# A change to a kernel

A Trainium2 kernel in raw Bass. Each change is traced through the code before it is run; then its result is given, and at the end why.

## The inputs

From the reference program:

~~~python
kernel_name = 'mk_adaln_d2_jaxref_r4_fc2bb1'
~~~

The reference program's inputs, by name, type and shape:

~~~text
L0_attn_x: float32 [4, 1024, 256]
L0_attn_wq_w: float32 [256, 256]
L0_attn_wq_b: float32 [256]
L0_attn_wk_w: float32 [256, 256]
L0_attn_wk_b: float32 [256]
L0_attn_wv_w: float32 [256, 256]
L0_attn_wv_b: float32 [256]
L0_attn_wo_w: float32 [256, 256]
L0_attn_wo_b: float32 [256]
L0_attn_qn_w: float32 [16]
L0_attn_kn_w: float32 [16]
L0_ffn_gate_v: float32 [8, 256]
L0_ffn_gate_g: float32 [8]
L0_ffn_gate_b: float32 [8]
L0_ffn_w1_v: float32 [8, 1024, 256]
L0_ffn_w1_g: float32 [8, 1024]
L0_ffn_b1: float32 [8, 1024]
L0_ffn_w2_v: float32 [8, 256, 1024]
L0_ffn_w2_g: float32 [8, 256]
L0_ffn_b2: float32 [8, 256]
L0_c: float32 [4, 256]
L0_wmod: float32 [256, 1536]
L1_attn_Wqkv: float32 [256, 768]
L1_attn_bqkv: float32 [768]
L1_attn_Wproj: float32 [256, 256]
L1_attn_bproj: float32 [256]
L1_ffn_ln_g: float32 [256]
L1_ffn_ln_b: float32 [256]
L1_ffn_rW: float32 [256, 8]
L1_ffn_rb: float32 [8]
L1_ffn_W1: float32 [8, 256, 512]
L1_ffn_b1: float32 [8, 512]
L1_ffn_W2: float32 [8, 512, 256]
L1_ffn_b2: float32 [8, 256]
L1_c: float32 [4, 256]
L1_wmod: float32 [256, 1536]
~~~

## The kernel

This version passes the check below. Parts that the changes do not touch are left out, as marked.

~~~python
from contextlib import ExitStack
import numpy as np
import concourse.bass as bass
from concourse import mybir
ACT = mybir.ActivationFunctionType
ALU = mybir.AluOpType
AX = mybir.AxisListType
F32 = mybir.dt.float32
BF16 = mybir.dt.bfloat16
F16 = mybir.dt.float16
U32 = mybir.dt.uint32
I32 = mybir.dt.int32
P = 128
B, L, D = 4, 1024, 256
LAYERS = 2
N_TOK = B * L
TILES = N_TOK // P
TPB = L // P
DC = D // P
HEADS, HD = 16, 16
HG = 4
STEPS = B * HEADS // HG
WINDOW = 64
EXPERTS = 8
ROWS = 256
XT = 2 * N_TOK // ROWS + EXPERTS - 1
META = 8
# ... lines 28 to 33 stand in the diff
GROUP = 64
QK_SCALE = 16.0
AUG = 4096.0
QK = 4
HALF = 512
HT = HALF // P
def constants():
    r = np.arange(P)
    out = {}
    out["c_ident"] = np.eye(P, dtype=np.float32)
    out["c_heads"] = (r[:, None] // HD == r[None, :] // HD).astype(np.float32)
    out["c_swap"] = ((r[:, None] ^ 1) == r[None, :]).astype(np.float32)
    q, k = r[:, None], r[None, :]
    causal = np.where(k <= q, 0.0, NEG).astype(np.float32)
    out["c_causal"] = causal
    prev = np.where(q - (k - P) < WINDOW, 0.0, NEG)
    diag = np.where((k <= q) & (q - k < WINDOW), 0.0, NEG)
    out["c_window"] = np.concatenate([prev, diag], 1).astype(np.float32)
    out["c_iota"] = np.tile(np.arange(64, dtype=np.float32), (P, 1))
    out["c_before"] = (r[:, None] < r[None, :]).astype(np.float32)
    inv = (1.0 / np.float32(10000.0) ** (np.arange(0, HD, 2, dtype=np.float32) / np.float32(HD))).astype(np.float32)
    ang = (np.arange(L, dtype=np.float32)[None, :] * inv[(r % HD) // 2][:, None]).astype(np.float32)
    sign = np.where(r % 2 == 0, -1.0, 1.0).astype(np.float32)[:, None]
    out["c_rope"] = (QK_SCALE * np.stack([np.cos(ang), np.sin(ang) * sign], 1)).astype(np.float32)
    meta = np.zeros((P, TILES, 4), np.float32)
    meta[:, :, 0] = np.arange(TILES)[None, :] * P + r[:, None]
    meta[:, :, 1] = np.arange(TILES)[None, :] // TPB
    out["c_meta"] = meta.reshape(P, TILES * 4)
    null = np.zeros((P, 2, 4), np.float32)
# ... lines 63 to 74 left out
class Program:
# ... lines 76 to 78 left out
    def sb(self, ctx, name, shape, dt=F32):
        return ctx.enter_context(self.nc.sbuf_tensor(name, shape, dt))
    def ps(self, ctx, name, shape, dt=F32):
        return ctx.enter_context(self.nc.psum_tensor(name, shape, dt))
    def sem(self, ctx, name):
        handle = ctx.enter_context(self.nc.semaphore(name))
        ctx.callback(lambda: self.nc.gpsimd.sem_clear(handle))
        return handle
# ... lines 87 to 97 left out
    def resident(self, ctx):
        self.x = self.sb(ctx, "x_res", [P, TILES, D])
        self.ident = self.sb(ctx, "ident", [P, P])
        self.ident_bf = self.sb(ctx, "ident_bf", [P, P], BF16)
        self.ident_h = self.sb(ctx, "ident_h", [P, P], F16)
        self.causal = self.sb(ctx, "causal", [P, P], BF16)
        self.window = self.sb(ctx, "window", [P, 2 * P], BF16)
# ... lines 105 to 116 left out
    def setup(self):
        nc, d = self.nc, self.dram
        with ExitStack() as ctx:
# ... lines 120 to 142 left out
            with nc.Block() as block:
# ... lines 144 to 163 left out
                def _(pool):
                    pool.memset(spare[:, :, :], 0.0).then_inc(spare_set, 1)
                    pool.wait_ge(const_in, 48)
                    pool.tensor_copy(self.ident_bf[:, :], self.ident[:, :]).then_inc(cast, 1)
                    pool.tensor_copy(self.ident_h[:, :], self.ident[:, :]).then_inc(cast, 1)
                    pool.tensor_copy(self.causal[:, :], stage[:, 0:P]).then_inc(cast, 1)
                    pool.tensor_copy(self.window[:, :], stage[:, P:3 * P]).then_inc(cast, 1)
# ... lines 171 to 175 left out
                def _(dve):
                    dve.wait_ge(sig, 1)
                    nc.vector.tensor_tensor(sT[:, :, :, :], cT[:, :, :, :], sgm[:, :, :, :], ALU.mult).then_inc(silu, 1)
                    for l in range(2):
# ... lines 180 to 184 left out
                        nc.vector.tensor_scalar(mod_row[:, l, 3, :], kind[:, 4, :], 1.0, None, ALU.add).then_inc(row_ready, 1)
# ... lines 186 to 188 left out
                        nc.vector.tensor_scalar(s, s, -1.0, None, ALU.add).then_inc(gate_ch, 1)
# ... lines 190 to 193 left out
                    for l in range(2):
                        dve.wait_ge(col_mm, l + 1)
                        cols = pcol[:, l, 0:12 * B].rearrange("p (m b) -> p m b", b=B)
                        nc.vector.tensor_copy(self.mod_col[:, l, :, :], cols).then_inc(mod_ch, 1)
                        dve.wait_ge(mod_ch, 2 * l + 1)
                        ca = self.mod_col[:, l, :, :].rearrange("p (g six) b -> p g six b", six=6)[:, :, 2:4, :]
                        nc.vector.tensor_scalar(ca, ca, 1.0, None, ALU.add).then_inc(mod_ch, 1)
                @block.tensor
                def _(pe):
# ... lines 203 to 209 left out
                    for l in range(2):
                        pe.wait_ge(mod_ready, l + 1)
                        for m in range(12):
                            tr = nc.tensor.transpose(pcol[:, l, m * B:(m + 1) * B], mod[:, l, m * P:(m + 1) * P], self.ident[0:B, 0:B])
                        tr.then_inc(col_mm, 1)
    def project(self, layer):
        nc, d = self.nc, self.dram
        rope = layer == 1
        with ExitStack() as ctx:
# ... lines 219 to 235 left out
            hT = sb("hT", [P, 2, DC, HALF])
            raw = sb("raw", [P, 2, HALF]) if not rope else None
            u = sb("u", [P, 4, HALF])
            side = sb("side", [P, 2, HALF])
            rn = sb("rn", [P, 2, HALF]) if rope else sb("rn", [P, 4, HT * HEADS_CH])
            wide = sb("wide", [P, HALF]) if not rope else None
            un = sb("un", [P, 4, HALF])
            part = sb("part", [P, 4, 2, HALF], F16)
# ... lines 244 to 271 left out
            with nc.Block() as block:
                @block.sync
                def _(sp):
# ... lines 275 to 279 left out
                    with nc.allow_non_contiguous_dma(reason="bias and norm columns"):
# ... lines 281 to 287 left out
                        else:
                            for j, n in enumerate("qkv"):
                                sp.dma_start(w[:, :, j * D:(j + 1) * D], d[f"L0_attn_w{n}_wT"].rearrange("(c p) n -> p c n", p=P)).then_inc(w_in, 16)
                            for j, n in enumerate("qk"):
# ... lines 292 to 300 left out
                    def slot(b, k):
# ... lines 302 to 308 left out
                        if at := unit(b, k, LAST):
                            n, q = UNITS * at[0] + at[1], at[1]
                            sp.wait_ge(lo_ready, n + 1)
                            sp.dma_start(pd[:, q % QK, :, bass.ds((2 * at[0] + q // QK) * HALF, HALF)], part[:, q % 4, :, :]).then_inc(part_out[q % 4], 16)
# ... lines 313 to 318 left out
                def _(pool):
# ... lines 320 to 323 left out
                    def slot(b, k):
# ... lines 325 to 330 left out
                        if rope and (at := unit(b, k, 1)):
# ... lines 332 to 336 left out
                            nc.gpsimd.tensor_tensor(side[:, q % 2, :], u[:, q % 4, :], cs[:, 0, half * HALF:(half + 1) * HALF], ALU.mult).then_inc(side_ready, 1)
                        if at := unit(b, k, LAST):
                            n, q = UNITS * at[0] + at[1], at[1]
                            pool.wait_ge(hi_ready, n + 1)
                            nc.gpsimd.tensor_tensor(part[:, q % 4, 1, :], un[:, q % 4, :], part[:, q % 4, 0, :], ALU.subtract).then_inc(lo_ready, 1)
                    run(pool, slot)
                @block.vector
                def _(dve):
# ... lines 345 to 349 left out
                    def slot(b, k):
# ... lines 351 to 364 left out
                        if at := unit(b, k, 1):
# ... lines 366 to 370 left out
                            nc.vector.tensor_tensor(vt[:, half, t, :, 0:HD], pv[:, q % 2, 0:D].rearrange("p (h e) -> p h e", e=HD),
                                                    bv[:, :].rearrange("p (h e) -> p h e", e=HD), ALU.add).then_inc(v_ready, 1)
# ... lines 373 to 377 left out
                        if norm:
                            n, q = UNITS * norm[0] + norm[1], norm[1]
                            dve.wait_ge(stats_ready, n + 1)
                            dve.sem_inc(stats_seen, 1)
                            nc.vector.bn_aggr(mv[:, q % 4, :], stats[:, q % 2, :]).then_inc(mv_ready, 1)
                        if at := unit(b, k, 2):
# ... lines 384 to 388 left out
                            else:
                                nc.vector.tensor_tensor(rn[:, q % 2, :], pax[:, q % 2, :], cs[:, 1, half * HALF:(half + 1) * HALF], ALU.mult).then_inc(mean_ready, 1)
# ... lines 391 to 398 left out
                        if rope and (at := unit(b, k, 2)):
# ... lines 400 to 404 left out
                            nc.vector.tensor_tensor(un[:, q % 4, :], side[:, q % 2, :], rn[:, q % 2, :], ALU.add).then_inc(un_ready, 1)
# ... lines 406 to 414 left out
                def _(act):
                    act.wait_ge(w_in, constants_in)
                    act.wait_ge(vt_set, 3)
                    def slot(b, k):
                        if not rope and (at := unit(b, k, 4)):
# ... lines 420 to 423 left out
                            nc.scalar.activation(wide[:, :].rearrange("p (g e) -> p g e", e=HD), rn[:, q % 4, :].unsqueeze(2).broadcast_to([P, HT * HEADS_CH, HD]),
# ... lines 425 to 460 left out
                        if at := unit(b, k, HIGH):
# ... lines 462 to 466 left out
                            nc.scalar.activation(part[:, q % 4, 0, :], un[:, q % 4, :], ACT.Copy).then_inc(hi_ready, 1)
                    run(act, slot)
                @block.tensor
                def _(pe):
                    pe.wait_ge(w_in, constants_in)
                    def slot(b, k):
                        if at := unit(b, k, 2 - AHEAD):
# ... lines 474 to 477 left out
                            for c in range(DC):
                                tr = nc.tensor.transpose(ptr[:, q % 2, c * P:(c + 1) * P], xn[:, q % 4, c * P:(c + 1) * P], self.ident[:, :])
                            tr.then_inc(tr_done, 1)
# ... lines 481 to 513 left out
                        if not rope and (at := unit(b, k, 4)):
# ... lines 515 to 518 left out
                            for t in range(HT):
                                mm = nc.tensor.matmul(pax[:, 1, t * P:(t + 1) * P], wide[:, t * P:(t + 1) * P], self.ident[:, :], start=True, stop=True)
                            mm.then_inc(spread_done, 1)
                    run(pe, slot)
    def max_units(self, layer):
        out = []
        for i in range(TPB):
            if layer == 0:
                for h0 in (0, 2):
                    out.append((i, (h0, h0 + 1), max(0, i * P - WINDOW), (i + 1) * P, 0))
                continue
            n = (i + 1) * P
            for heads in ([(0, 1)] if n <= HALF // 2 else [(0,), (1,)]):
                for part in range(1 if n <= HALF else 2):
                    for h0 in (0, 2):
                        out.append((i, tuple(h0 + h for h in heads), part * HALF, min(n, HALF * part + HALF), part))
        return out
    def exp_units(self, layer):
        out = []
        for c in range(2):
            unit = []
            for j in range(TPB):
                lo, hi = j * P, (L if layer else (j + 1) * P + WINDOW)
                lo, hi = max(lo, HALF * c), min(hi, HALF * c + HALF)
                if lo < hi:
                    unit.append((j, lo - HALF * c, hi - HALF * c))
            out.append(unit)
        return out
    def attend(self, layer):
        nc = self.nc
        with ExitStack() as ctx:
            T = f"a{layer}_"
            SETS = 4
            NPB = 4
            sb = lambda n, s, t=F32: self.sb(ctx, T + n, s, t)
            sem = lambda n: self.sem(ctx, T + n)
            Ks = [sb(f"Ks{i}", [GROUP + KAUG, HG // 2, L], F16) for i in range(SETS)]
            Qs = [sb(f"Qs{i}", [GROUP + KAUG, HG // 2, L], F16) for i in range(SETS)]
            V4 = [sb(f"V4{i}", [P, TPB, HG, 2 * HD]) for i in range(SETS)]
            probs = sb("probs", [P, NPB, HG, HALF])
            mx = sb("mx", [P, 2, 2, HG, TPB])
            nmr = sb("nmr", [P, HG * TPB])
            nms = sb("nms", [P, 2, HG * TPB], F16)
# ... lines 562 to 567 stand in the diff
            pacc = self.ps(ctx, T + "pacc", [P, 512])
            aug_in = sem("aug_in")
            kq_in = [sem(f"kq_in{i}") for i in range(SETS)]
            max_in = [sem(f"max_in{i}") for i in range(SETS)]
# ... lines 572 to 577 stand in the diff
            NM = len(maxu)
            halves = self.exp_units(layer)
            expu, of_v = [], []
            for c in range(2):
                for k, (j, q0, q1) in enumerate(halves[c]):
                    per = 2 if q1 - q0 <= HALF // 2 else 1
                    heads = (0, 2) if per == 2 else (0, 2, 1, 3)
                    of_v.append(range(len(expu), len(expu) + len(heads)))
                    expu += [(c, k, j, q0, q1, h, per) for h in heads]
            NE = len(expu)
            NV = len(of_v)
            E0 = len(halves[0])
            assert SETS * NV % NPB == 0
            cuts = []
            for v in range(NV):
                c, k, j, q0, q1, _, _ = expu[of_v[v][0]]
                off, parts = c * HALF + q0 - j * P, []
                if off == 0:
                    parts.append((q0, q0 + P, True))
                if layer == 0:
                    parts.append((q0 + max(0, WINDOW - off), q1, False))
                cuts.append((off, parts))
            cut_v = [v for v in range(NV) if cuts[v][1]]
            NC = len(cut_v)
            twice_v = [v for v in range(NV) if len(cuts[v][1]) == 2]
            LATE = 2
            seq = []
            for v in range(NV):
                seq += [("st", u) for u in of_v[v][::2]]
                seq.append(("pv", v - LATE))
                if v == LATE:
                    seq.append(("oT", 1))
                if v == E0 + LATE:
                    seq.append(("oT", 0))
            NP = NM // 2
            EARLY = round(NP * (0.45 if layer else 0.6))
# ... lines 614 to 620 stand in the diff
            for item in seq:
                plan.append(item)
                if item[0] != "st":
                    continue
                act_sum += act_cost(item[1])
                while m < NP and (dve_sum + dve_cost[m] / 2) * act_all <= act_sum * dve_all:
                    plan.append(("max", order[m]) if m < NP - EARLY else ("early", order[m]))
                    dve_sum += dve_cost[m]
                    m += 1
                    if m == NP - EARLY:
                        plan.append(("nm", 0))
                        nm_at = act_sum
                if nm_at is not None and act_sum > nm_at + TURN * act_all:
                    plan.append(("nmT", 0))
                    nm_at = None
            assert m == NP and ("nmT", 0) in plan
            copy_at = 2 * sum(kind == "st" for kind, _ in plan[:plan.index(("nmT", 0))]) - 1
            ring_s, ring_m = [], []
            for kind, a in plan:
                if kind == "st":
                    ring_s += [("st", a), ("st", a + 1)]
                elif kind == "nmT":
                    ring_s.append(("nmT", 0))
                elif kind in ("max", "early"):
                    ring_m += [(kind, 2 * a), (kind, 2 * a + 1)]
                elif kind == "oT":
                    ring_m.append(("oT", a))
            RS, RM = len(ring_s), len(ring_m)
# ... lines 649 to 656 left out
                g = par * length + at
                n = next(n for n in range(1, 2 * banks) if ring[g - n] == ring[g])
                return (0, at - n) if n <= at else (1, at - n + length)
            def free_s(pe, par, s, unit):
                ago, r = before(par, ring_s.index(unit), RS, NBS)
                if isinstance(s, int) and ring_s[r][0] == "nmT" and s - ago == STEPS - 1:
                    more, r = before((par - ago) % SETS, r, RS, NBS)
                    ago += more
                kind, u = ring_s[r]
                if isinstance(s, int) and s < ago:
                    return
                if kind == "st":
                    pe.wait_ge(exp_done, NE * (s - ago) + u + 1)
                else:
                    pe.wait_ge(nmp_ready, s - ago + 2)
            def free_m(pe, par, s, unit):
                r = ring_m.index(unit) - NBM
                ago = 0 if r >= 0 else 1
                kind, a = ring_m[r]
                if isinstance(s, int) and s == 0 and (ago or (kind, a) == ("oT", 1)):
                    pe.wait_ge(m_done, NM + 2 * EARLY + (r if ago else r - NBM) + 1)
                elif kind == "oT":
                    pe.wait_ge(norm_done, 2 * (s - ago) + 2 - a)
                else:
                    n = NM + 2 * EARLY + NM * (s - ago) + nth_max[r] + 1
                    if isinstance(s, int):
                        n = min(n, NM * STEPS)
                    pe.wait_ge(m_done, n)
# ... lines 685 to 691 stand in the diff
                pd = self.parts_d[layer]
                for dst, base, slots in ((Qs[par], 0, SLOT_Q), (Ks[par], D, SLOT_K)):
                    for r in range(2):
                        row = bass.ds(hg * (HG * HD) + base + r * (2 * HD), 2 * HD)
                        for s, part in enumerate(slots):
                            src = pd[part, row, bass.ds(b * L, L)].rearrange("(g e) n -> e g n", e=HD)
                            sp.dma_start(dst[r * GROUP + s * HD:r * GROUP + (s + 1) * HD, :, :], src).then_inc(kq_in[par], 16)
                vsrc = self.v_d[layer][bass.ds(b * L, L), bass.ds(hg * (HG * 2 * HD), HG * 2 * HD)].rearrange("(t p) n -> p t n", p=P)
                sp.dma_start(V4[par][:, :, :, :].rearrange("p t h e -> p t (h e)"), vsrc).then_inc(kq_in[par], 16)
            def send_max(eng, par, s):
                eng.wait_ge(nmp_ready, s + 1)
                for r in range(2):
                    for p in range(2):
                        row = r * GROUP + KROWS + p
                        eng.dma_start(Qs[par][row:row + 1, :, :].rearrange("a h (i q) -> a (h i) q", q=P), nmp[2 * TPB * r:2 * TPB * (r + 1), p, :]).then_inc(max_in[par], 16)
            def pe_max(pe, at, par, s, pair, body=None):
# ... lines 708 to 714 stand in the diff
                        pe.wait_ge(m_done, NM * s + u - NBM + 1)
                    for k, h in enumerate(hs):
                        mm = nc.tensor.matmul(pmx[:, at[n], k * cols:(k + 1) * cols], rows(Qs, par, h, KROWS)[:, i * P:(i + 1) * P],
                                              rows(Ks, par, h, KROWS)[:, k0:k1], start=(k == 0), stop=not diag, skip_group_check=True)
                    if not diag:
# ... lines 720 to 730 stand in the diff
                    mm = nc.tensor.matmul(pst[0:HG * TPB, at, p * P:(p + 1) * P], nms[:, p, :], self.ident_h[:, :], start=True, stop=True, skip_group_check=True)
                mm.then_inc(nmT_done, 1)
            def pe_st(pe, par, s, first):
                for u in (first, first + 1):
                    c, k, j, q0, q1, h0, per = expu[u]
                    free_s(pe, par, s, ("st", u))
                    g0, g1 = c * HALF + q0, c * HALF + q1
                    for n in range(per):
                        mm = nc.tensor.matmul(pst[:, bank_s(par, ("st", u)), n * (q1 - q0):(n + 1) * (q1 - q0)], rows(Ks, par, h0 + n, KAUG)[:, j * P:(j + 1) * P],
                                              rows(Qs, par, h0 + n, KAUG)[:, g0:g1], start=True, stop=True, skip_group_check=True)
                    mm.then_inc(st_done, 1)
            def pe_pv(pe, par, s, v):
                c, k, j, q0, q1, _, _ = expu[of_v[v][0]]
                pe.wait_ge(exp_done, NE * s + of_v[v][-1] + 1)
                if v in cut_v:
                    pe.wait_ge(cut_done, NC * s + cut_v.index(v) + 1)
                if k == 0 and used(2 * s + c):
                    pe.wait_ge(acc_out, 2 * s + c)
                for h in range(HG):
                    mm = nc.tensor.matmul(pacc[32 * h:32 * h + 32, q0:q1], V4[par][:, j, h, :], probs[:, (par * NV + v) % NPB, h, q0:q1],
                                          start=(k == 0), stop=(k == len(halves[c]) - 1), skip_group_check=True)
                mm.then_inc(pv_done, 1)
            def pe_oT(pe, s, c, at):
                pe.wait_ge(acc_out, 2 * s + c + 1)
                for t in range(4):
                    tr = nc.tensor.transpose(pmx[:, at, t * P:(t + 1) * P], oT[:, t * P:(t + 1) * P], self.ident[:, :])
                tr.then_inc(oT_done, 1)
            def pe_body(pe, par, b, ahead):
                s = SETS * b + par
                for kind, a in plan:
                    if kind == "st":
                        pe_st(pe, par, s, a)
                    elif kind == "pv" and a >= 0:
                        pe_pv(pe, par, s, a)
                    elif kind == "pv" and used(s):
                        pe_pv(pe, (par - 1) % SETS, s - 1, NV + a)
                    elif kind == "oT" and used(s + 1 - a):
                        free_m(pe, par, s, (kind, a))
                        pe_oT(pe, s - a, a, bank_m(par, (kind, a)))
                    elif ahead > 0 and kind == "max":
                        pe_max(pe, [bank_m(par, (kind, 2 * a + n)) for n in range(2)], (par + 1) % SETS, s + 1, a, (par, s, kind))
                    elif ahead > 1 and kind == "early":
                        if a == 0:
                            pe.wait_ge(kq_in[(par + 2) % SETS], 16 * loads * (b + (par + 2) // SETS) + 16 * loads)
                        pe_max(pe, [bank_m(par, (kind, 2 * a + n)) for n in range(2)], (par + 2) % SETS, s + 2, a, (par, s, kind))
                    elif ahead > 0 and kind == "nmT":
                        free_s(pe, par, s, ("nmT", 0))
                        pe_nmT(pe, s + 1, bank_s(par, ("nmT", 0)))
            def dve_max(dve, at, par, s, pair):
                for n, u in enumerate((2 * pair, 2 * pair + 1)):
# ... lines 781 to 786 stand in the diff
                if layer:
                    dve.wait_ge(m_done, NM * s + NM)
                    nc.vector.tensor_tensor(mx[:, par % 2, 0, :, 4:8], mx[:, par % 2, 0, :, 4:8], mx[:, par % 2, 1, :, 4:8], ALU.min).then_inc(nm_ready, 1)
            def pool_split(pool, par, s):
                if layer:
                    pool.wait_ge(nm_ready, s + 1)
                else:
                    pool.wait_ge(m_done, NM * s + NM)
                if used(s):
                    pool.wait_ge(nmT_done, s)
                nm = mx[:, par % 2, 0, :, :].rearrange("p h i -> p (h i)")
                nc.gpsimd.tensor_scalar(nmr[:, :], nm, 1.0 / AUG, None, ALU.mult).then_inc(split, 1)
                pool.wait_ge(split, 2 * s + 1)
                nc.gpsimd.tensor_copy(nms[:, 0, :], nmr[:, :]).then_inc(split, 1)
                pool.wait_ge(split, 2 * s + 2)
                nc.gpsimd.tensor_tensor(nms[:, 1, :], nmr[:, :], nms[:, 0, :], ALU.subtract).then_inc(nms_ready, 1)
            def pool_cut(pool, par, s, v):
                off, parts = cuts[v]
                buf = (par * NV + v) % NPB
                q0 = expu[of_v[v][0]][3]
                pool.wait_ge(exp_done, NE * s + of_v[v][-1] + 1)
                for n, (c0, c1, causal) in enumerate(parts):
                    if n:
                        ins.then_inc(cut, 1)
                        pool.wait_ge(cut, len(twice_v) * s + twice_v.index(v) + 1)
                    p = probs[:, buf, :, c0:c1]
                    first = off + c0 - q0
                    if causal:
                        ins = nc.gpsimd.affine_select(p, p, [[0, HG], [1, c1 - c0]], ALU.is_ge, 0.0, base=first, channel_multiplier=-1)
# ... lines 816 to 828 left out
            def dve_norm(dve, s, c, tile, col, at):
                dve.wait_ge(oT_done, 2 * s + c + 1)
                dve.wait_ge(norm_done, 2 * s + c + 1)
                src = pmx[:, at, :].rearrange("p (t h e) -> p t h e", t=4, e=2 * HD)
                nc.vector.reciprocal(rden[:, :, :], src[:, :, :, HD]).then_inc(norm_ch, 1)
                dve.wait_ge(norm_ch, 2 * s + c + 1)
                dst = self.attn[:, bass.ds(tile, 4), bass.ds(col, HG * HD)].rearrange("p t (h e) -> p t h e", e=HD)
                nc.vector.tensor_tensor(dst, src[:, :, :, 0:HD], rden[:, :, :].unsqueeze(3).broadcast_to([P, 4, HG, HD]), ALU.mult).then_inc(norm_done, 1)
# ... lines 837 to 853 left out
            def act_step(act, hg, s, ahead):
                for u, (c, k, j, q0, q1, h, per) in enumerate(expu):
                    v = next(i for i, us in enumerate(of_v) if u in us)
# ... lines 857 to 859 left out
                    src = pst[:, bank_s(hg, ("st", u)), 0:per * (q1 - q0)].rearrange("p (h n) -> p h n", h=per)
                    nc.scalar.activation(probs[:, (hg * NV + v) % NPB, h:h + per, q0:q1], src, ACT.Exp, scale=HD ** -0.5 / QK_SCALE ** 2).then_inc(exp_done, 1)
# ... lines 862 to 867 left out
            with nc.Block() as block:
                @block.gpsimd
                def _(pool):
# ... lines 871 to 877 left out
                    for s in range(STEPS):
                        if s < XT * ROWS // (A * P):
# ... lines 880 to 882 left out
                            fill = zero[:, :, :].bitcast(U32).rearrange("p a n -> p (a n)").unsqueeze(1).broadcast_to([P, A // 2, WIDE])
# ... lines 884 to 887 left out
                def _(sp):
# ... lines 889 to 892 left out
                    with sp.Fori(0, B - 1) as b:
                        for hg in range(SETS):
# ... lines 895 to 901 left out
                            sp.sem_inc(step_over, 1)
                    load(sp, SETS - 1, B - 1, SETS - 1)
                    for s in range(STEPS - SETS, STEPS - 1):
                        send_max(sp, (s + 1) % SETS, s + 1)
                @block.tensor
                def _(pe):
                    pe.wait_ge(kq_in[0], 16 * loads)
                    first = lambda s, u: [(NM * s + u + n - NM - 2 * EARLY) % NBM for n in range(2)]
                    for a in range(NP):
                        pe_max(pe, first(0, 2 * a), 0, 0, a)
                    pe_nmT(pe, 0, 0)
                    pe.wait_ge(kq_in[1], 16 * loads)
                    for a in range(EARLY):
                        pe_max(pe, first(1, 2 * a), 1, 1, a)
                    pe.wait_ge(aug_in, 16 * SETS * 2)
                    def turn(b, last):
                        for hg in range(SETS):
                            pe.wait_ge(max_in[hg], 64 * b + 64)
                            pe_body(pe, hg, b, SETS - 1 - hg if last else 2)
                    turn(0, False)
                    with pe.Fori(1, B - 1) as b:
                        turn(b, False)
                    turn(B - 1, True)
                    for v in range(NV - LATE, NV):
                        pe_pv(pe, SETS - 1, STEPS - 1, v)
                    pe.wait_ge(m_done, NM * STEPS)
                    pe.wait_ge(norm_done, 2 * STEPS)
                    pe_oT(pe, STEPS - 1, 1, 0)
# ... lines 930 to 935 stand in the diff
                    dve.sem_inc(norm_done, 1)
                    for a in range(EARLY):
                        dve_max(dve, first(1, 2 * a), 1, 1, a)
                    def turn(b, last):
                        for hg in range(SETS):
                            dve_step(dve, hg, b, SETS - 1 - hg if last else 2)
                    turn(0, False)
                    with dve.Fori(1, B - 1) as b:
                        turn(b, False)
                    turn(B - 1, True)
                    dve_norm(dve, STEPS - 1, 1, TPB * (B - 1) + 4, (SETS - 1) * HG * HD, 0)
                @block.scalar
                def _(act):
                    for i in range(SETS):
                        for r in range(2):
                            act.dma_start(Ks[i][r * GROUP + KROWS:r * GROUP + KAUG, :, :].rearrange("a h n -> a (h n)"), self.dram["c_aug"]).then_inc(aug_in, 16)
                    act_nm(act, 0, 0)
                    send_max(act, 0, 0)
                    def turn(b, last):
                        for hg in range(SETS):
                            act_step(act, hg, SETS * b + hg, SETS - 1 - hg if last else 2)
                    turn(0, False)
                    with act.Fori(1, B - 1) as b:
                        turn(b, False)
                    turn(B - 1, True)
                    act_sums(act, STEPS - 1, 1)
    def out_project(self, layer):
        nc, d = self.nc, self.dram
        with ExitStack() as ctx:
# ... lines 965 to 969 left out
            at = sb("at", [P, 2, 2, D])
# ... lines 971 to 974 left out
            py = self.ps(ctx, T + "py", [P, 2, 512])
# ... lines 976 to 991 left out
            with nc.Block() as block:
# ... lines 993 to 1013 left out
                def _(pe):
                    pe.wait_ge(w_in, 48)
                    def slot(b, k):
                        if u := at_unit(b, k, 0):
# ... lines 1018 to 1021 left out
                            for t in range(2):
                                for c in range(DC):
                                    tr = nc.tensor.transpose(ptr[:, h, (t * DC + c) * P:(t * DC + c + 1) * P], at[:, h, t, c * P:(c + 1) * P], self.ident[:, :])
                            tr.then_inc(tr_done, 1)
# ... lines 1026 to 1036 left out
                def _(dve):
                    dve.wait_ge(w_in, 48)
                    def slot(b, k):
                        if u := at_unit(b, k, 1):
# ... lines 1041 to 1044 left out
                            nc.vector.tensor_tensor(y[:, h, :, :], py[:, h, :].rearrange("p (t n) -> p t n", t=2),
                                                    bo[:, :].unsqueeze(1).broadcast_to([P, 2, D]), ALU.add).then_inc(y_ready, 1)
                            dve.wait_ge(y_ready, n + 1)
                            nc.vector.tensor_tensor(y[:, h, :, :], y[:, h, :, :], gate[:, bass.ds(ub, 1), :].broadcast_to([P, 2, D]), ALU.mult).then_inc(gated, 1)
                            dve.wait_ge(gated, n + 1)
                            nc.vector.tensor_tensor(pair(self.x, n), pair(self.x, n), y[:, h, :, :], ALU.add).then_inc(x_done, 1)
# ... lines 1051 to 1079 left out
    def moe_weights(self, layer):
# ... lines 1081 to 1084 left out
        with ExitStack() as ctx:
# ... lines 1086 to 1109 left out
            with nc.Block() as block:
# ... lines 1111 to 1148 left out
                def _(act):
                    act.sem_inc(ss2, 2)
# ... lines 1151 to 1171 left out
                def _(pe):
# ... lines 1173 to 1175 left out
                    pe.sem_inc(root, 2)
# ... lines 1177 to 1194 left out
                def _(dve):
                    if normed:
                        dve.wait_ge(g2_in, 16)
                        dve.sem_inc(s2_ready, 2)
# ... lines 1199 to 1215 left out
                    if normed:
# ... lines 1217 to 1219 left out
                        nc.vector.tensor_tensor(sum1[:, 0, :], sum1[:, 0, :], sum1[:, 1, :], ALU.add).then_inc(sum_ready, 1)
# ... lines 1221 to 1228 left out
    def moe_input(self, layer):
        nc, d, T = self.nc, self.dram, self.T
        twice = layer == 1
        with ExitStack() as ctx:
# ... lines 1233 to 1235 left out
            NORMS = 2 if twice else 1
# ... lines 1237 to 1278 left out
            with nc.Block() as block:
                @block.gpsimd
                def _(pool):
# ... lines 1282 to 1285 left out
                    def slot(b, k):
                        if twice and (u := at(b, k, 1)):
# ... lines 1288 to 1291 left out
                            pool.sem_inc(lo_next, 1)
                            nc.gpsimd.tensor_tensor(gh[:, h, :, :], zs[:, 0, h, :, :],
                                                    rows[:, 2, bass.ds(ub, 1), :].broadcast_to([P, HT, D]), ALU.mult).then_inc(gh_ready, 1)
                        if u := at(b, k, FINAL):
                            n, h, _ = u
                            pool.wait_ge(hi_done, n + 1)
                            pool.sem_inc(lo_next, 1)
# ... lines 1299 to 1302 left out
                def _(sp):
# ... lines 1304 to 1308 left out
                    for j, kind in enumerate(KINDS):
# ... lines 1310 to 1320 left out
                def _(act):
# ... lines 1322 to 1327 left out
                    def slot(b, k):
                        for i in range(NORMS):
                            if u := at(b, k, i):
# ... lines 1331 to 1341 left out
                                for t in range(HT):
                                    src = self.x[:, bass.ds(HT * n + t, 1), :].rearrange("p a d -> p (a d)") if i == 0 else zs[:, 0, h, t, :]
                                    nc.scalar.activation(zs[:, i, h, t, :], src, ACT.Identity, bias=shift[:, i, h, t:t + 1], scale=rstd[:, i, h, t:t + 1]).then_inc(normed[i], 1)
# ... lines 1345 to 1353 left out
                def _(pe):
# ... lines 1355 to 1361 left out
                    def slot(b, k):
                        if u := at(b, k, FINAL):
# ... lines 1364 to 1367 left out
                            for t in range(HT + 1):
                                if t < HT:
                                    for c in range(DC):
                                        tr = nc.tensor.transpose(ptr[:, t % 2, c * P:(c + 1) * P], zs[:, NORMS - 1, h, t, c * P:(c + 1) * P], self.ident[:, :])
                                    tr.then_inc(tr_done, 1)
                                if t >= 1:
                                    pe.wait_ge(zT_ready, HT * n + t)
                                    for c in range(DC):
                                        mm = nc.tensor.matmul(plg[:, h, (t - 1) * EXPERTS:t * EXPERTS], zT[:, (t - 1) % 2, c, :], self.gw[:, c, :],
                                                              start=(c == 0), stop=(c == DC - 1), skip_group_check=True)
# ... lines 1378 to 1380 left out
                def _(dve):
# ... lines 1382 to 1393 left out
                    def moments(i, n, h):
                        for t in range(HT):
                            src = self.x[:, bass.ds(HT * n + t, 1), :].rearrange("p a d -> p (a d)") if i == 0 else zs[:, 0, h, t, :]
                            nc.vector.bn_stats(stats[:, i, t, :], src).then_inc(stats_ready[i], 1)
                        dve.wait_ge(stats_ready[i], HT * n + HT)
                        dve.sem_inc(stats_seen[i], 1)
# ... lines 1400 to 1408 left out
                    def scale(i, n, h, ub):
                        z = zs[:, i, h, :, :]
                        if i == 0:
                            by, plus = (rows[:, j, bass.ds(ub, 1), :].broadcast_to([P, HT, D]) for j in (1, 0))
                        else:
                            by, plus = (lnr[:, j, :].unsqueeze(1).broadcast_to([P, HT, D]) for j in (0, 1))
# ... lines 1415 to 1417 left out
                        nc.vector.tensor_tensor(z, z, plus, ALU.add).then_inc(z_ready[i], 1)
                    def slot(b, k):
# ... lines 1420 to 1425 left out
                        if twice:
# ... lines 1427 to 1429 left out
                            if u := at(b, k, 2):
# ... lines 1431 to 1434 left out
                                nc.vector.tensor_tensor(xh, xh, gh[:, h, :, :], ALU.add).then_inc(x_ready, 1)
                            if u := at(b, k, 1):
                                inverse(1, *u[:2])
                        if u := at(b, k, FINAL + 1):
# ... lines 1439 to 1441 left out
                            src = plg[:, h, 0:HT * EXPERTS].rearrange("p (t e) -> p t e", e=EXPERTS)
                            erow = lambda a: a[:, :].unsqueeze(1).broadcast_to([P, HT, EXPERTS])
                            if not twice:
                                nc.vector.tensor_tensor(lt[:, h, :, :], src, erow(self.gs), ALU.mult).then_inc(lt_ready, 1)
                                dve.wait_ge(lt_ready, n + 1)
                                src = lt[:, h, :, :]
                            nc.vector.tensor_tensor(out, src, erow(self.gb), ALU.add).then_inc(lg_out, 1)
                    run(dve, slot)
    def moe_route(self, layer):
        nc, d, T = self.nc, self.dram, self.T
        TE = TILES * EXPERTS
        with ExitStack() as ctx:
# ... lines 1454 to 1458 left out
            te = {n: sb("te_" + n, [P, TILES, EXPERTS]) for n in ("eq", "oh1", "oh2", "mask")}
            et = {n: sb("et_" + n, [P, EXPERTS, TILES]) for n in ("cnt", "sum", "slot")}
            best = sb("best", [P, 2, TILES])
            at = sb("at", [P, TILES])
# ... lines 1463 to 1475 left out
            with nc.Block() as block:
# ... lines 1477 to 1489 left out
                def _(pe):
# ... lines 1491 to 1493 left out
                    mask = te["mask"][:, :, :].rearrange("p t e -> p e t")
                    nc.tensor.matmul(pw[:, 0:TE], low[:, :], mask, start=True, stop=True)
                    nc.tensor.matmul(pc[:, 0:TE], ones[:, 0:P], mask, start=True, stop=True).then_inc(sums, 1)
                @block.vector
                def _(dve):
# ... lines 1499 to 1505 left out
                    eq, oh1, oh2, mask, tmp = (te[k][:, :, :] for k in ("eq", "oh1", "oh2", "mask", "tmp"))
                    over_e = lambda a: a.unsqueeze(2).broadcast_to([P, TILES, EXPERTS])
                    over_t = lambda a: a.unsqueeze(1).broadcast_to([P, TILES, EXPERTS])
                    dve.wait_ge(const_in, 32)
                    dve.wait_ge(ones_set, 1)
                    link(ts(i99[:, :], iota[:, 0:EXPERTS], -99.0, None, ALU.add))
                    def choose(src, k, oh):
                        link(nc.vector.tensor_reduce(best[:, k, :], src, AX.X, ALU.max))
                        link(tt(eq, src, over_e(best[:, k, :]), ALU.is_equal))
# ... lines 1515 to 1518 left out
                    link(nc.vector.scalar_tensor_tensor(out=tmp, in0=oh1, scalar=-1e38, in1=lg, op0=ALU.mult, op1=ALU.add))
                    choose(tmp, 1, oh2)
                    tt(mask, oh1, oh2, ALU.add).then_inc(mask_ready, 1)
                    if layer == 1:
                        tt(tmp, lg, over_e(best[:, 0, :]), ALU.subtract).then_inc(shifted, 1)
                        dve.wait_ge(ex_ready, 1)
                        link(nc.vector.tensor_reduce(at[:, :], tmp, AX.X, ALU.add))
                        link(nc.vector.reciprocal(at[:, :], at[:, :]))
                        link(tt(tmp, tmp, over_e(at[:, :]), ALU.mult))
                        for k, oh in enumerate((oh1, oh2)):
                            link(tt(eq, tmp, oh, ALU.mult))
                            link(nc.vector.tensor_reduce(self.wt[:, k, :], eq, AX.X, ALU.add))
                        link(tt(at[:, :], self.wt[:, 0, :], self.wt[:, 1, :], ALU.add))
                        link(ts(at[:, :], at[:, :], 1e-8, None, ALU.max))
                        link(nc.vector.reciprocal(at[:, :], at[:, :]))
                        link(tt(self.wt[:, :, :], self.wt[:, :, :], at[:, :].unsqueeze(1).broadcast_to([P, 2, TILES]), ALU.mult))
# ... lines 1535 to 1540 left out
                    link(nc.vector.tensor_tensor_scan(flat(tot), ones[:, 0:TE], flat(cnt), 0.0, ALU.mult, ALU.add))
# ... lines 1542 to 1545 left out
                    link(tt(cmp16[:, :, :], ne.unsqueeze(2).broadcast_to([P, EXPERTS, M]), thr[:, :].unsqueeze(1).broadcast_to([P, EXPERTS, M]), ALU.is_gt))
                    link(nc.vector.tensor_reduce(ne, cmp16[:, :, :], AX.X, ALU.add))
                    link(nc.vector.tensor_tensor_scan(incl, ones[:, 0:EXPERTS], ne, 0.0, ALU.mult, ALU.add))
# ... lines 1549 to 1551 left out
                    link(tt(slot, slot, base.unsqueeze(2).broadcast_to([P, EXPERTS, TILES]), ALU.add))
                    link(tt(flat(slot), flat(slot), pw[:, 0:TE], ALU.add))
                    for k, oh in enumerate((oh1, oh2)):
                        link(tt(eq, oh, slot.rearrange("p e t -> p t e"), ALU.mult))
                        link(nc.vector.tensor_reduce(fl[:, k, :], eq, AX.X, ALU.add))
                    link(nc.vector.tensor_copy(self.slot[:, :, :], fl[:, :, :]))
                    E1 = EXPERTS - 1
                    link(tt(cmpj[:, :, :], e8["incl"][:, 0:E1].unsqueeze(1).broadcast_to([P, XT, E1]), iota[:, 0:XT].unsqueeze(2).broadcast_to([P, XT, E1]), ALU.is_le))
                    link(nc.vector.tensor_reduce(oj, cmpj[:, :, :], AX.X, ALU.add))
                    link(nc.vector.tensor_copy(self.owner[:, :], oj))
    def moe_tiles(self, layer):
# ... lines 1563 to 1565 left out
        with ExitStack() as ctx:
# ... lines 1567 to 1586 left out
            py = self.ps(ctx, T + "py", [P, 2, 512])
# ... lines 1588 to 1595 left out
            with nc.Block() as block:
# ... lines 1597 to 1619 left out
                def _(pool):
# ... lines 1621 to 1627 left out
                    def add_rows(j):
                        if j or layer:
                            pool.wait_ge(acc_out, acc0 + 32 * j)
                        for a in range(2):
                            pool.wait_ge(yb_ready, 2 * j + a + 1)
                            pool.indirect_dma_start(self.x_d[:, :], bass.IndirectOffsetOnAxis(ap=rowid[:, j, 0, a:a + 1], axis=0),
                                                    y[:, j % 2, a, :], None, compute_op=ALU.add).then_inc(acc_out, 16)
# ... lines 1635 to 1641 left out
                def _(pe):
                    def turned(j, par, n_in):
                        pe.wait_ge(x_in[par], n_in)
                        for hl in range(2):
                            for c in range(DC):
                                for a in range(2):
                                    o = ((hl * DC + c) * 2 + a) * P
                                    tr = nc.tensor.transpose(pt[:, par, o:o + P], xr[:, par, a, hl * D + c * P:hl * D + (c + 1) * P], self.ident_h[:, :])
                        tr.then_inc(tr_done, 1)
                    def first(j, par):
                        e = nc.tensor.value_load(self.owner[0:1, bass.ds(j, 1)], min_val=0, max_val=EXPERTS - 1)
                        pe.wait_ge(xT_ready, j + 1)
                        for m in range(NH):
# ... lines 1655 to 1657 left out
                            for c in range(DC):
                                for i, (wp, xp) in enumerate(PAIRS):
                                    mm = nc.tensor.matmul(ph[:, (G * par + g) % 4, q * ROWS:(q + 1) * ROWS], self.w1[:, bass.ds(e, 1), c, wp, m * P:(m + 1) * P].rearrange("p a n -> p (a n)"),
                                                          xT[:, par, xp, c, :], start=(c == 0 and i == 0), stop=(c == DC - 1 and i == 2), skip_group_check=True)
                            mm.then_inc(h_done, 1)
                    def second(j, par):
                        e = nc.tensor.value_load(self.owner[0:1, bass.ds(j, 1)], min_val=0, max_val=EXPERTS - 1)
                        for a in range(2):
                            pe.wait_ge(y_taken, 2 * j + a + 1)
                            for m in range(NH):
                                if a == 0 and m % 2 == 0:
                                    pe.wait_ge(lo_done, G * j + m // 2 + 3)
                                for i, (wp, hp) in enumerate(PAIRS):
# ... lines 1671 to 1689 left out
                def _(act):
                    act.sem_inc(act_done, 8)
# ... lines 1692 to 1709 left out
                def _(dve):
                    dve.sem_inc(lo_done, 2)
                    dve.sem_inc(y_taken, 2)
                    dve.wait_ge(b2_in, 16)
                    def out(j, par, half):
# ... lines 1715 to 1718 left out
                        for a in range(2):
                            dve.wait_ge(y_done, 2 * j + a + 1)
                            src = py[:, a, 0:D]
                            if layer == 0:
                                nc.vector.tensor_tensor(ys[:, a, :], src, self.s2[:, bass.ds(e, 1), :].rearrange("p a n -> p (a n)"), ALU.mult).then_inc(ys_ready, 1)
                                dve.wait_ge(ys_ready, 2 * j + a + 1)
                                src = ys[:, a, :]
                            nc.vector.tensor_tensor(y[:, par, a, :], src, b2[:, bass.ds(e, 1), :].rearrange("p a n -> p (a n)"), ALU.add).then_inc(y_taken, 1)
# ... lines 1727 to 1788 left out
~~~

## The check

Each version is built for the chip and then run in the instruction-level simulator with its race detector on. The run must end, and the outputs must be finite and agree with the reference within bounds. A version can fail by a data race, a semaphore race, a deadlock, NaN or inf, wrong values, a read of memory that it has not written, or a refusal by the build. The simulator fills memory that was never written with NaN and refuses most reads of bytes that still belong to an earlier tile.

## Change 1, to the kernel above

~~~diff
--- before.py
+++ after.py
@@ -28,6 +28,7 @@
 WIDE = 2 * D + META
 EPS = 1e-5
 NEG = -1e30
+BIG = 3e38
 SLOTS = 3
 KROWS = SLOTS * HD
 KAUG = KROWS + 2
@@ -562,6 +563,9 @@
             nmp = sb("nmp", [HG * TPB, 2, P], F16)
             oT = sb("oT", [P, HALF])
             rden = sb("rden", [P, 4, HG])
+            cover = sb("cover", [P, HALF], BF16) if layer else self.window
+            CW = HALF if layer else 2 * P
+            waste = sb("waste", [P, 1])
             NBS, NBM = 3, 4
             pst = self.ps(ctx, T + "pst", [P, NBS, 512])
             pmx = self.ps(ctx, T + "pmx", [P, NBM, 512])
@@ -572,6 +576,7 @@
             s_done, m_done, nm_ready, split, nms_ready, nmT_done, nmp_ready = (sem(n) for n in ("s_done", "m_done", "nm_ready", "split", "nms_ready", "nmT_done", "nmp_ready"))
             st_done, exp_done, cut, cut_done, pv_done, acc_out, oT_done, norm_ch, norm_done = (
                 sem(n) for n in ("st_done", "exp_done", "cut", "cut_done", "pv_done", "acc_out", "oT_done", "norm_ch", "norm_done"))
+            cover_set = sem("cover_set")
             zero, zeroed = sb("zero", [P, 2, WIDE], F16), sem("zeroed")
             step_over = sem("step_over")
             maxu = self.max_units(layer)
@@ -614,7 +619,10 @@
             TURN = 0.08 if layer else 0.16
             order = list(range(EARLY, NP)) + list(range(EARLY))
             heads_of = lambda u: len(maxu[u][1])
-            dve_cost = [2 * (heads_of(2 * p) * (maxu[2 * p][3] - maxu[2 * p][2]) + 64) for p in order]
+            diagonal = lambda u: maxu[u][3] == (maxu[u][0] + 1) * P
+            covered = lambda u: diagonal(u) and (layer == 0 or heads_of(u) == 1)
+            reductions = lambda u: heads_of(u) if covered(u) else 1
+            dve_cost = [2 * (heads_of(2 * p) * (maxu[2 * p][3] - maxu[2 * p][2]) + 64 * reductions(2 * p)) for p in order]
             act_cost = lambda u: 2 * (expu[u][6] * (expu[u][4] - expu[u][3]) + 64)
             act_all, dve_all = sum(act_cost(a) for kind, a in seq if kind == "st"), sum(dve_cost)
             plan, m, act_sum, dve_sum, nm_at = [], 0, 0, 0, None
@@ -685,7 +693,6 @@
             def rows(a, par, h, count):
                 g = GROUP * (h // 2)
                 return a[par][g:g + count, h % 2, :]
-            mask = self.causal if layer else self.window
             loads = 4 * SLOTS + 1
             SLOT_Q, SLOT_K = (0, 0, 1), (0, 1, 0)
             def load(sp, par, b, hg):
@@ -708,7 +715,7 @@
                 for n, u in enumerate((2 * pair, 2 * pair + 1)):
                     i, hs, k0, k1, part = maxu[u]
                     cols = k1 - k0
-                    diag = k1 == (i + 1) * P
+                    diag = diagonal(u) and not covered(u)
                     if body is not None:
                         free_m(pe, body[0], body[1], (body[2], u))
                     elif used(NM * s + u - NBM + 1):
@@ -720,11 +727,9 @@
                         mm.then_inc(s_done, 1)
                 if diag:
                     nh = len(hs)
-                    wide = P if layer else cols
-                    m = mask[:, :] if layer else mask[:, 2 * P - cols:2 * P]
                     for n in range(2):
-                        out = pmx[:, at[n], 0:nh * cols].rearrange("p (h n) -> p h n", n=cols)[:, :, cols - wide:cols]
-                        nc.tensor.matmul(out, self.ident_bf[:, :], m.unsqueeze(1).broadcast_to([P, nh, wide]), start=False, stop=True, skip_group_check=True).then_inc(s_done, 1)
+                        out = pmx[:, at[n], 0:nh * cols].rearrange("p (h n) -> p h n", n=cols)[:, :, cols - P:cols]
+                        nc.tensor.matmul(out, self.ident_bf[:, :], self.causal[:, :].unsqueeze(1).broadcast_to([P, nh, P]), start=False, stop=True, skip_group_check=True).then_inc(s_done, 1)
             def pe_nmT(pe, s, at):
                 pe.wait_ge(nms_ready, s + 1)
                 for p in range(2):
@@ -781,6 +786,12 @@
                     i, hs, k0, k1, part = maxu[u]
                     dve.wait_ge(s_done, NM * s + u + 1)
                     cols = k1 - k0
+                    if covered(u):
+                        for k, h in enumerate(hs):
+                            tr = nc.vector.tensor_tensor_reduce(waste[:, 0:1].broadcast_to([P, cols]), pmx[:, at[n], k * cols:(k + 1) * cols], cover[:, CW - cols:CW],
+                                                                -1.0, BIG, ALU.add, ALU.min, mx[:, par % 2, part, h, i:i + 1])
+                        tr.then_inc(m_done, 1)
+                        continue
                     src = pmx[:, at[n], 0:len(hs) * cols].rearrange("p (h n) -> p h n", n=cols)
                     nc.vector.tensor_reduce(mx[:, par % 2, part, hs[0]:hs[0] + len(hs), i], src, AX.X, ALU.max, negate=True).then_inc(m_done, 1)
             def dve_nm(dve, par, s):
@@ -930,6 +941,10 @@
                 @block.vector
                 def _(dve):
                     first = lambda s, u: [(NM * s + u + n - NM - 2 * EARLY) % NBM for n in range(2)]
+                    if layer:
+                        nc.vector.memset(cover[:, 0:HALF - P], 0.0).then_inc(cover_set, 1)
+                        nc.vector.tensor_copy(cover[:, HALF - P:HALF], self.causal[:, :]).then_inc(cover_set, 1)
+                        dve.wait_ge(cover_set, 2)
                     for a in range(NP):
                         dve_max(dve, first(0, 2 * a), 0, 0, a)
                     dve_nm(dve, 0, 0)
~~~

### Trace

1. The diff, in order.
 - `BIG = 3e38` is a new constant.
 - `attend` gains `cover` (bf16 [128, 512] in layer 1, an alias of `self.window` in layer 0), `CW`, and `waste` (fp32 [128, 1]).
 - `cover_set` is a new semaphore.
 - `diagonal`, `covered` and `reductions` are new; `dve_cost` changes.
 - `mask` goes away.
 - `pe_max` skips the mask matmul for covered units. The remaining one uses `self.causal` on the last P columns of each `pmx` slot.
 - `dve_max` runs one `tensor_tensor_reduce` per head on covered units, writing `waste` and `mx`.
 - The vector block fills `cover` before its first maximum.

2. Is each diagonal unit masked exactly once? In layer 0, unit (i=0, heads 0,1) has k0=0, k1=128, so `diagonal` and `covered` hold and the PE flag `diag` is False. In layer 1, i=0 and i=1 hold two heads, so they are not covered and PE adds the causal mask. From i=2 there is one head per unit: i=3 part 0 has k1=512=(3+1)*128 and is covered. For i=4, part 0 has k1=512, not 640, so it is not diagonal; part 1 has k0=512, k1=640 and is covered. For i=7 the covered unit is part 1 with 512 columns. The two units of each pair share i, heads form and part, so the `diag` left over from the loop fits both. Each case gets one mask.

3. Does the cover slice align? Layer 0, i=1: k0=64, cols=192, and `cover[:, 64:256]` starts at key 64 of the previous tile, as the window constant has it. i=0 takes columns 128:256, the diagonal half. i=7 takes keys 832:1024 and again 64:256. Layer 1, i=4 part 1: cols=128, slice 384:512 is the causal tile. i=7 part 1: cols=512, 384 zeros and then the causal tile. All aligned.

4. Arithmetic: (score + mask) times -1.0, reduced by min from 3e38. The masked value becomes about +1e30, below 3e38 and finite in fp32. The minimum of the negated scores is the negated maximum, which `tensor_reduce(..., ALU.max, negate=True)` gave. Layer 1's later `ALU.min` across parts still joins values of that sign.

5. Operands: `pmx` is the only PSUM tensor input and `cover` is in SBUF, so the Trainium skill's limit of one PSUM tensor input (PSUM page) holds. The mix of fp32 and bf16 inputs is a read conversion. Two heads in layer 0 read columns 0:192 and 192:384 of one 512-word bank, in bounds. The output broadcasts one fp32 element over `cols` positions, so the element count agrees.

6. Does PE signal once per unit? For covered units `diag` is False, `if not diag` increments `s_done` through the last matmul, and the trailing block is skipped. For the diagonal units that are not covered the mask matmul does it, and for the units that are not diagonal the last score matmul does. The total remains NM per step, matching `dve.wait_ge(s_done, NM * s + u + 1)`. The stop flag is set by `stop=not diag`. The first matmul clears the bank's bits and the second head overwrites disjoint columns.

7. Does DVE signal once per unit? `tr.then_inc(m_done, 1)` follows the head loop, then `continue`, so one increment. In layer 0 the first head's instruction carries none. PE's reuse of the bank and `pool_split`'s read of `mx` rest on the second instruction's completion. The Trainium skill calls the VectorE queue strict FIFO, which supports that the earlier read finished.

8. Who writes `cover`? In layer 1 the memset writes columns 0:384 and the copy 384:512, disjoint, each incrementing `cover_set`, and `wait_ge(cover_set, 2)` precedes the first reader. `self.causal` and `self.window` come from pool copies in `setup`, an earlier block. The read is ordered.

9. Plan: extra cost of 64 per reduction can at most shift where maxima fall. At the last `st` item `act_sum` equals `act_all`, and `dve_sum + cost/2` is below `dve_all` for the last pair, so m reaches NP. The rings derive from the same plan for all engines. The ring helper's omitted lines cannot be checked here. No cycle appears.

10. What orders the writes of `waste`? Layer 0, pair 0, unit 0: head 0 writes `waste[:, 0:1]` and head 1 writes the same four bytes per partition next, with no wait between and no semaphore on the first. Unit 1 begins with `dve.wait_ge(s_done, 2)`, a PE count. PE raised it for unit 1's matmul, and the first units of the ring need no `m_done`, so nothing there covers unit 0's DVE write. In layer 1, covered neighbours such as i=3 units also share `waste` on PE waits alone.

11. Does same-engine order close that? The Trainium skill's VectorE page says the DRAIN between ops is a start-to-start gap, not a data-visibility fence, and that AWS's compiler treats a same-engine read-after-write as needing a semaphore. Its measured cases are read-after-write; `waste` is never read. The surrounding code treats DVE reuse as needing own-engine waits: `dve_norm` waits on `norm_done` before rewriting `rden`, and `out_project` waits on `y_ready` before rewriting `y`. The new write has no such wait, so it is two accesses to the same bytes that no semaphore orders. FIFO issue alone is the remaining defence.

12. Weighing: masks, slices, signs, counts and the fill of `cover` close. The one open place is `waste`, rewritten by back-to-back DVE instructions without a completion wait, from layer 0's first unit on every schedule. The forecast is a reported write-after-write race there, with a pass possible if in-order DVE writes count as ordered.

Verdict before the run: it fails with a data race (chance of passing: 42 in 100).

### Result

The version was refused by the build.

~~~text
AssertionError: ISA TENSOR_TENSOR_REDUCE_ADD_MIN output 0 (a0_waste): the access pattern [[1, 128], [0, 128]] ([step, count] pairs, steps in elements) names some elements more than once. No semaphore wait can go between two writes of one instruction, and bass does not define which of them stays (an accumulating DMA loses additions). Name each element once, or split the instruction into several, each waiting for the one before to complete.
  line 96, in build: self.attend(layer)
  line 941, in attend: @block.vector
  line 949, in _: dve_max(dve, first(0, 2 * a), 0, 0, a)
  line 791, in dve_max: tr = nc.vector.tensor_tensor_reduce(waste[:, 0:1].broadcast_to([P, cols]), pmx[:, at[n], k * cols:(k + 1) * cols], cover[:, CW - cols:CW],
~~~

## Trying a fix

The message names `a0_waste`, output 0 of the layer 0 `tensor_tensor_reduce`. Its pattern [[1, 128], [0, 128]] means 128 partitions and then a step of 0 with a count of 128: unit (i=0, heads 0,1) has k0=0 and k1=128, so cols=128. `waste[:, 0:1].broadcast_to([P, cols])` therefore names one word 128 times in one instruction. The change added both that view and the one-word tensor. Step 5 matched the element count but not the distinctness of the elements. The repair must give every product its own element. A wider `waste` would do so, but all reductions would still rewrite it without a wait, the concern of step 10. Writing the products over their own scores in `pmx` gives separate columns per head and a bank that PE already refills only after `m_done`. No other printed output is a broadcast; the others are inputs.

~~~diff
--- before.py
+++ after.py
@@ -566,5 +566,4 @@
             cover = sb("cover", [P, HALF], BF16) if layer else self.window
             CW = HALF if layer else 2 * P
-            waste = sb("waste", [P, 1])
             NBS, NBM = 3, 4
             pst = self.ps(ctx, T + "pst", [P, NBS, 512])
@@ -789,5 +788,6 @@
                     if covered(u):
                         for k, h in enumerate(hs):
-                            tr = nc.vector.tensor_tensor_reduce(waste[:, 0:1].broadcast_to([P, cols]), pmx[:, at[n], k * cols:(k + 1) * cols], cover[:, CW - cols:CW],
+                            scores = pmx[:, at[n], k * cols:(k + 1) * cols]
+                            tr = nc.vector.tensor_tensor_reduce(scores, scores, cover[:, CW - cols:CW],
                                                                 -1.0, BIG, ALU.add, ALU.min, mx[:, par % 2, part, h, i:i + 1])
                         tr.then_inc(m_done, 1)
~~~

Input and output now share one unit-step fp32 view, so no element is named twice and the shared scratch is gone. The next start=True matmul clears the bits of the bank, and VectorE writes do not set them, so the overwritten scores are harmless. The risks are a build rule on in-place PSUM output, the changed `dve_cost`, and layer 0's first head, which has no increment of its own and relies on in-order completion before `m_done`. A pass is more likely than not. Chance of passing: 75 in 100.

The patched version passed the check.

The pass confirms that the build accepts the in-place output and that the check reports no race over the overwritten scores; the patched version was not run on a chip. The patch cures the fault: each product has its own element. It gives up only the raw scores, which no printed line reads after the reduction, and keeps the covered reductions whole. A scratch tile of full width was the other place to mend, and it was not tried. That PE refills an overwritten bank only after `m_done` is read from `free_m`, but it also rests on `bank_m`, whose lines are left out.

## Why change 1 failed

The deciding rule comes from the build's message: one instruction's output must name each element once, because no semaphore wait can go between two of its writes. The Trainium skill's DMA page states the like rule for DMA destinations. Before the change the only output here was that of `tensor_reduce`, a slice of `mx` with one element per head, so nothing repeated.

On a chip. The build refuses this version, so no program exists and nothing reaches a chip.

The trace in hindsight. Step 5 went wrong. It accepted the output with "The output broadcasts one fp32 element over `cols` positions, so the element count agrees". A matching count was taken for legality; whether an output may repeat an element was not asked.

Steps 10 and 11 looked at the right tile but at the overlap between two instructions, and missed the overlap inside one. The race that step 12 forecast was never tested, because the build stopped first. The patched version has no `waste`, and each head writes its own columns of the bank, so its pass does not settle that suspicion either way.

The pass bears out the counts of steps 6 and 7: one increment each of `s_done` and `m_done` per unit, with that of `m_done` on the last head's instruction, was enough for the check even with the first head writing `pmx` as well as reading it.

To carry over. When a change gives an instruction a new output view, a throwaway one included, expand its access pattern and check that each element is named once; a dimension of step 0 and count above 1 may serve in an input but is refused in an output, even where the element count matches.
